# A change to a kernel

A Trainium2 kernel in raw Bass. Each change is traced through the code before it is run; then its result is given, and at the end why.

## The inputs

The reference program's inputs, by name, type and shape:

~~~text
x: float32 [8, 64, 512]
ctx_1024: float32 [8, 1601, 256]
L0_xattn_Wq: float32 [512, 2048]
L0_xattn_Wk: float32 [256, 2048]
L0_xattn_Wv: float32 [256, 2048]
L0_xattn_Wo: float32 [2048, 512]
L0_xattn_gq: float32 [128]
L0_xattn_gk: float32 [128]
L0_attn_w_attn: float32 [512, 1536]
L0_attn_b_attn: float32 [1536]
L0_attn_w_proj: float32 [512, 512]
L0_attn_b_proj: float32 [512]
L0_ffn_w_gate_up: float32 [4096, 512]
L0_ffn_w_proj: float32 [512, 2048]
~~~

## The kernel

This version passes the check below. Parts that the changes do not touch are left out, as marked.

~~~python
import itertools
from contextlib import ExitStack
import concourse.bass as bass
import numpy as np
from concourse import mybir
F32 = mybir.dt.float32
F32R = mybir.dt.float32r
BF16 = mybir.dt.bfloat16
ALU = mybir.AluOpType
ACT = mybir.ActivationFunctionType
AX_X = mybir.AxisListType.X
P = 128
BANK = 512
# ... lines 14 to 16 left out
        self.nc, self.at, self.end = nc, start, end
    def take(self, name, shape, dt=F32):
        size = int(np.prod(shape[1:])) * mybir.dt.size(dt)
        size = -(-size // 32) * 32
        assert self.at + size <= self.end, (name, self.at, size, self.end)
        t = self.nc.alloc_sbuf_tensor_at(name, shape, dt, offset=self.at)
        self.at += size
        return t
def products(pe, dst, l_hi, l_lo, r_hi, r_lo, first, last):
    pe.matmul(dst, l_hi, r_hi, start=first, stop=False)
    pe.matmul(dst, l_hi, r_lo, start=False, stop=False)
    return pe.matmul(dst, l_lo, r_hi, start=False, stop=last)
def low_part(dve, lo, src, hi):
    return dve.tensor_tensor(lo, src, hi.bitcast(F32), ALU.subtract)
def perceiver_block(nc, x, ctx, ctxT, wq, wk, wkT, wv, wo, gq, gk, w_attn, b_qk, b_v, w_proj, b_proj,
                    wguT, wpT, out):
    B, TQ, DM = x.shape
    TK, CD = ctx.shape[1], ctx.shape[2]
    HD = gq.shape[0]
    H = wq.shape[1] // HD
    NT = B * TQ
    MT = NT // P
    KD = DM // P
    KC = CD // P
    HQ = H * TQ
    GH = BANK // HD
    NG = H // GH
    TT = -(-TK // P)
    SH = 16
    SD = DM // SH
    FF = wpT.shape[0]
    FT = FF // P
    NJ = FF // BANK
    NQK = 2 * DM // P
# ... lines 51 to 54 left out
    with ExitStack() as whole:
# ... lines 56 to 58 left out
        def bank(i, n=1):
            return ps[:, i * BANK:(i + n) * BANK]
# ... lines 61 to 67 left out
        ident = lasting.take("ident", [P, P])
        neg_half = lasting.take("neg_half", [P, 16])
        resid = lasting.take("resid", [P, MT, DM])
        gain = lasting.take("gain", [P, 1])
        gk_col = lasting.take("gk_col", [P, 1])
# ... lines 73 to 92 left out
        work = Region(nc, keys_end, top)
# ... lines 94 to 113 left out
        N = len(tiles)
        PART = 8
        LAST = (B - 1) * TT
# ... lines 117 to 133 left out
        work = Region(nc, keys_end, top)
# ... lines 135 to 178 left out
        pc_hi0 = value_work.take("pc_hi0", [P, KC, B, TQ], F32R)
# ... lines 180 to 182 left out
        assert value_work.at == w_at
# ... lines 184 to 187 left out
        pc_lo = value_work.take("pc_lo", [P, NH3, KC, B, TQ], F32R)
        attn_end = keys_end + 102 * KIB
        assert value_work.at <= attn_end
        attn_weights = Region(nc, attn_end, top)
        wa_hi = attn_weights.take("wa_hi", [P, 2, KD, BANK], F32R)
        wa_lo = attn_weights.take("wa_lo", [P, 2, KD, BANK], F32R)
# ... lines 194 to 206 stand in the diff
        bias_qk = work.take("bias_qk", [P, NQK])
        mask = work.take("mask", [P, TQ])
        mask_b = work.take("mask_b", [P, TQ])
        row_max = work.take("row_max", [P, 2, SH])
        row_scale = work.take("row_scale", [P, 2, SH])
        p_diag = work.take("p_diag", [P, 2, SH, P])
        pT = work.take("pT", [P, 4, BANK])
        wa_raw3 = work.take("wa_raw3", [P, KD, BANK])
        over = Region(nc, lasting_end, keys_end)
        w_bf = over.take("w_bf", [P, 3 * NJ, 4, BANK], BF16)
        wa_raw2 = over.take("wa_raw2", [P, KD, BANK])
        over_pc_raw0 = pc_raw0[:].rearrange("p b k n -> p (b k n)").rearrange("p (k n) -> p k n", k=2 * KD)
        wa_raw = (over_pc_raw0[:, 0:KD], over_pc_raw0[:, KD:2 * KD], wa_raw2[:], wa_raw3[:])
# ... lines 220 to 226 stand in the diff
        hT_hi = work.take("hT_hi", [P, 2, BANK], F32R)
        hT_lo = work.take("hT_lo", [P, 2, BANK], F32R)
        h_sq = work.take("h_sq", [P, 2, BANK])
        sq_sum = work.take("sq_sum", [P, BANK])
# ... lines 231 to 257 left out
        consts = sem("consts")
# ... lines 259 to 301 left out
        w_bf_in = sem("w_bf_in")
        wa_hi_done, wa_lo_done = sem("wa_hi_done"), sem("wa_lo_done")
        mask_done = sem("mask_done")
        x1_done = sem("x1_done")
        qk_mm, qk_biased = sem("qk_mm"), sem("qk_biased")
        v_mm, v_biased = sem("v_mm"), sem("v_biased")
        causal_mm, causal_scaled, causal_max, causal_shift, causal_exped = (
            sem("causal_mm"), sem("causal_scaled"), sem("causal_max"), sem("causal_shift"), sem("causal_exped"))
        causal_sum, causal_rec, diag_top, diag_low = (
            sem("causal_sum"), sem("causal_rec"), sem("diag_top"), sem("diag_low"))
        pT_turned, pT_copied, attend_mm = sem("pT_turned"), sem("pT_copied"), sem("attend_mm")
        aT_hi_done, aT_lo_done, biased = sem("aT_hi_done"), sem("aT_lo_done"), sem("biased")
        proj_mm, x2_done = sem("proj_mm"), sem("x2_done")
        wide_dve, wide_act, wide_pool = sem("wide_dve"), sem("wide_act"), sem("wide_pool")
# ... lines 316 to 339 left out
        def context_before(u):
            if u in EARLY_CN.values():
                return None
            return max(v for v in range(u) if v not in EARLY_CN.values() and v % 3 == u % 3) if u >= 3 else None
# ... lines 344 to 355 left out
        for f in range(FT):
            j, fc = f // 4, f % 4
            if fc == 0:
# ... lines 359 to 364 stand in the diff
            pe.wait_ge(wide_act, i + 1)
            pe.wait_ge(wide_pool, 3 * min(i + 1, 2) + 2 * late)
            if late:
                pe.wait_ge(wide_dve, late)
        GATE_BANKS, UP_BANKS = (0, 6), (1, 7)
        Q_BANKS, T_BANKS, F_BANKS = (7, 0, 1), (2, 3), (4, 5, 6)
        NQT = NG * MT
        WK_STEPS = (1, 3, 5, 7, 8, 10, 11, 13)
# ... lines 373 to 379 stand in the diff
        PW = BANK // P
        HPB = SH // 4
        width = GH * TQ
        def pe_program(pe):
            for m in range(MT):
                if m == 0:
                    pe.wait_ge(consts, 3)
# ... lines 387 to 389 left out
                for k in range(KD):
                    t = pe.transpose(bank(m % 2)[:, k * P:(k + 1) * P], q_n[:, m % 2, k * P:(k + 1) * P], ident[:])
# ... lines 392 to 405 left out
            def key_bank(s, g):
                kb, cols, i = g % 2, slice(g * BANK, (g + 1) * BANK), s % 4
# ... lines 408 to 412 left out
                for k in range(KC):
                    done = products(pe, bank(kb), cT_hi[:, i, k], cT_lo[:, i, k],
# ... lines 415 to 417 left out
            for n in range(NQT + 3):
                g, m = divmod(n, MT)
                if n < NQT:
                    cols = slice(m * P, (m + 1) * P)
# ... lines 422 to 427 left out
                    for k in range(KD):
                        if m == 0:
                            pe.wait_ge(wq_lo_done, KD * g + k + 1)
                        done = products(pe, bank(Q_BANKS[n % 3]), xT_hi[:, k, cols], xT_lo[:, k, cols],
# ... lines 432 to 451 left out
            def scores(s, half):
# ... lines 453 to 461 left out
                for k in range(KC):
                    done = products(pe, bank(S_BANK + half), cT_hi[:, i, k], cT_lo[:, i, k],
# ... lines 464 to 466 left out
            def denominators(v):
# ... lines 468 to 474 left out
                for half in range(2):
# ... lines 476 to 480 left out
                    done = pe.matmul(dst, ones[0:n], lo[:, hh], start=False, stop=v == N - 1)
# ... lines 482 to 484 left out
            def weighted_context(v, c2):
# ... lines 486 to 501 left out
                for half in range(2):
                    hh = slice(half * BANK, (half + 1) * BANK)
                    done = products(pe, bank(first + c2 * 2 + half), c_hi[:, cc], c_lo[:, cc], hi[:, hh], lo[:, hh], t == 0 or v == LAST + PART,
                                    t == TT - 1 or v == LAST + PART - 1)
                if c2 == 1 and v == LAST + PART:
                    done = denominators(v)
                done.then_inc(av_mm, 1)
            def last_context():
# ... lines 510 to 515 left out
                for half in range(2):
                    hh = slice(half * BANK, (half + 1) * BANK)
                    for c2 in range(KC):
                        cc = slice(c2 * P, (c2 + 1) * P)
                        done = products(pe, bank(PART_AV_BANK + c2 * 2 + half), c_hi[:, cc], c_lo[:, cc], hi[:, hh],
# ... lines 521 to 547 left out
            def value(head, b0, b1):
# ... lines 549 to 557 left out
                for k in range(KC):
                    sums_hi, sums_lo = (pc[:, b0:b1].rearrange("p b q -> p (b q)") for pc in (pc_hi[i][:, k], pc_lo[:, i, k]))
                    done = products(pe, bank(bk)[:, b0 * TQ:b1 * TQ], wv_hi[:, i, k], wv_lo[:, i, k], sums_hi, sums_lo,
# ... lines 561 to 563 left out
            def value_output(m, heads):
                cols = slice(m * P, (m + 1) * P)
                pe.wait_ge(oT_lo_done, heads[-1] + 1)
                pe.wait_ge(wo_lo_done, heads[-1] + 1)
                if heads[0] == 0 and O_BANK + m == PART_SUM_BANK + 1:
                    pe.wait_ge(sum_refined, 2 * (B - 1) + 3)
                for hd in heads:
                    done = products(pe, bank(O_BANK + m), oT_hi[:, hd % NH3, cols], oT_lo[:, hd % NH3, cols],
                                    wo_hi[:, hd % NH4], wo_lo[:, hd % NH4], hd == 0, hd == H - 1)
                if heads[-1] == H - 1:
                    done.then_inc(o_done, 1)
                elif len(heads) == 1 and m == MT - 1:
                    done.then_inc(wo_mm, 1)
            value(0, 0, B - 1)
            value(0, B - 1, B)
            value(1, 0, B)
            for head in range(H - NH3):
                for m in range(MT):
# ... lines 582 to 589 stand in the diff
                    pe.wait_ge(ln_lo, MT + m - 1)
                for k in range(KD):
                    t = pe.transpose(bank(2 + m % 2)[:, k * P:(k + 1) * P], normed[:, m % 2, k * P:(k + 1) * P],
                                     ident[:])
                t.then_inc(ln_turned, 1)
            def qk_chunk(m0, j):
                n, jj, i = j // PW, j % PW, QK_CHUNKS.index((m0, j))
                ws, toks = slice(jj * P, (jj + 1) * P), slice(m0 * P, (m0 + 2) * P)
                if j == 0:
                    pe.wait_ge(ln_lo, MT + m0 + 2)
                    pe.wait_ge(wa_lo_done, 2 * KD)
                if i < 2:
# ... lines 602 to 608 stand in the diff
                for k in range(KD):
# ... lines 610 to 628 stand in the diff
                    pe.wait_ge(ln_lo, MT + MT)
                else:
                    pe.wait_ge(causal_scaled, 4 * m)
                for j in range(HPB):
                    for r in range(4):
                        rows = slice(r * SD, (r + 1) * SD)
                        for half in range(2):
                            tk = slice(m * P + half * TQ, m * P + (half + 1) * TQ)
# ... lines 637 to 684 stand in the diff
                    pe.wait_ge(causal_scaled, 4 * MT)
                if m >= 2:
                    pe.wait_ge(ln_lo, 2 * MT + m - 1)
                for k in range(KD):
                    t = pe.transpose(bank(2 + m % 2)[:, k * P:(k + 1) * P], normed[:, m % 2, k * P:(k + 1) * P],
# ... lines 690 to 721 stand in the diff
                if f % 4 == 0:
# ... lines 723 to 729 stand in the diff
                if f == 0 and m0 == 2:
                    pe.wait_ge(ln_lo, 2 * MT + MT)
                if f == 1:
                    if up:
                        pe.wait_ge(x2_done, MT)
                    else:
                        pe.wait_ge(aT_lo_done, MT)
                if f >= 2:
                    if up:
                        pe.wait_ge(h_done, f - 1)
                    else:
                        pe.wait_ge(silu_done, f - 1)
                for k in range(KD):
                    pe.matmul(bank(bk)[:, toks], wt[:, blk, k, ws], zT_hi[:, k, toks], start=k == 0, stop=False)
                    done = pe.matmul(bank(bk)[:, toks], wt[:, blk, k, ws], zT_lo[:, k, toks],
                                     start=False, stop=k == KD - 1)
                if m1 == MT:
                    done.then_inc(up_mm if up else gate_mm, 1)
            def down(f):
# ... lines 749 to 751 left out
                for m in range(MT):
                    cols = slice(m * P, (m + 1) * P)
                    dst, w = bank(2 + m), wt[:, 3 * (f // 4) + 2, f % 4]
                    if f == 0:
                        if m < 2:
                            pe.wait_ge(ln_lo, 2 * MT + MT)
                        else:
                            pe.wait_ge(pT_copied, 4 * MT)
                    pe.matmul(dst, hT_hi[:, f % 2, cols], w, start=f == 0, stop=False)
                    done = pe.matmul(dst, hT_lo[:, f % 2, cols], w, start=False, stop=f == FT - 1)
                    if m == MT - 1 or f == FT - 1:
                        done.then_inc(down_mm, 1)
# ... lines 764 to 771 stand in the diff
                gate_or_up(f, 1, 2 if f < 2 else 0, MT)
                if f > 0:
                    down(f - 1)
# ... lines 775 to 777 left out
            for m in range(MT):
                cols = slice(m * P, (m + 1) * P)
                pe.matmul(bank(7)[:, m:m + 1], sq_sum[:, cols], ones_col[:], start=True, stop=False)
                done = pe.matmul(bank(7)[:, m:m + 1], h_sq[:, (FT - 1) % 2, cols], ones_col[:], start=False, stop=True)
            done.then_inc(ssq_mm, 1)
            down(FT - 1)
        def dve_program(dve):
            def stats(m, first, r):
                i = r * MT + m
                dve.wait_ge(*first)
                dve.bn_stats(stat[:, m, 0:6], resid[:, m, :]).then_inc(ln_stat, 1)
# ... lines 789 to 796 left out
            def low_turned(m, bk, hi, lo, r):
                cols = slice(m * P, (m + 1) * P)
                dve.wait_ge(ln_hi, r * MT + m + 1)
                low_part(dve, lo[:, :, cols], bank(bk).rearrange("p (k t) -> p k t", k=KD),
                         hi[:, :, cols]).then_inc(ln_lo, 1)
# ... lines 802 to 809 left out
            def low_wk(i):
                k, cols = i // NG, slice(i % NG * BANK, (i % NG + 1) * BANK)
# ... lines 812 to 840 left out
            for n in range(NQT + 3):
                g, m = divmod(n, MT)
                if n >= 3:
# ... lines 844 to 846 left out
                    cols = slice(mi * P, (mi + 1) * P)
# ... lines 848 to 1149 left out
            def low_wa(n, k):
                i = [(0, 0), (1, 0), (0, 1), (1, 1), (0, 2), (1, 2), (0, 3), (1, 3)].index((n, k)) \
                    if n < 2 else n * KD + k
                dve.wait_ge(wa_hi_done, i + 1)
                low_part(dve, wa_lo[:, n % 2, k], wa_raw[n][:, k], wa_hi[:, n % 2, k]).then_inc(wa_lo_done, 1)
# ... lines 1155 to 1164 left out
            for head in range(H):
                dve.wait_ge(oT_hi_done, head + 1)
                low_part(dve, oT_lo[:, head % NH3], bank(value_bank(head)), oT_hi[:, head % NH3]).then_inc(oT_lo_done, 1)
# ... lines 1168 to 1171 left out
                if head + 2 < H:
                    low_head_weights(head + 2)
                    low_pc(head + 2)
                if head == 1:
# ... lines 1176 to 1186 stand in the diff
                    dve.wait_ge(ln_turned, MT + m - 1)
                norm(m, normed[:, m % 2, :], 1)
            def value_bias(m):
                dve.wait_ge(v_mm, m + 1)
                if m == 0:
                    dve.wait_ge(bias_in[1], 16)
                dve.tensor_tensor(v_nat[:, m], bank(6 + m % 2), bias_v[:], ALU.add).then_inc(v_biased, 1)
            def causal_shifted(m):
                i = m % 2
                dve.wait_ge(causal_mm, m + 1)
                if m == 0:
                    dve.wait_ge(mask_done, 1)
                if m >= 2:
                    dve.wait_ge(diag_top, m - 1)
                    dve.wait_ge(diag_low, m - 1)
                for r in range(4):
                    dve.scalar_tensor_tensor(
                        out=sc[:, i].rearrange("p (j r) k -> p r j k", r=4)[:, r],
                        in0=bank(r)[:, 0:HPB * TQ].rearrange("p (j k) -> p j k", j=HPB),
                        scalar=float(SD) ** -0.5,
                        in1=mask[:].unsqueeze(1).broadcast_to([P, HPB, TQ]),
                        op0=ALU.mult, op1=ALU.add).then_inc(causal_scaled, 1)
# ... lines 1209 to 1221 stand in the diff
                    dve.wait_ge(consts, 12)
                if m >= 2:
# ... lines 1224 to 1287 stand in the diff
                dve.wait_ge(up_mm, f + 1)
                if f >= 2:
                    dve.wait_ge(h_squared, f - 1)
                dve.tensor_tensor(hT[:, i], silu[:, i], bank(UP_BANKS[i]), ALU.mult).then_inc(h_done, 1)
# ... lines 1292 to 1299 stand in the diff
            dve.tensor_scalar(h_rstd[:], bank(7)[:, 0:MT], 1.0 / FF, FFN_EPS, ALU.mult, ALU.add).then_inc(h_var, 1)
            dve.wait_ge(h_rstd_done, 1)
            for m in range(MT):
                dve.wait_ge(down_mm, FT - 1 + m + 1)
                dve.scalar_tensor_tensor(out=y_out[:, m], in0=bank(2 + m), scalar=h_rstd[:, m:m + 1],
                                         in1=resid[:, m, :], op0=ALU.mult, op1=ALU.add).then_inc(y_done, 1)
        def act_program(act):
            act.preload_act_table_set("natural_log_exp_and_others")
            def high_turned(m, bk, hi, r):
                act.wait_ge(ln_turned, r * MT + m + 1)
                act.copy(hi[:, :, m * P:(m + 1) * P], bank(bk).rearrange("p (k t) -> p k t", k=KD)).then_inc(ln_hi, 1)
            def high_wq(g, k):
# ... lines 1312 to 1315 left out
                act.copy(wq_hi[:, g % 2, k], wq_raw[:, g % 2, k]).then_inc(wq_hi_done, 1)
# ... lines 1317 to 1323 left out
            def high_wk(i):
                k, cols = i // NG, slice(i % NG * BANK, (i % NG + 1) * BANK)
# ... lines 1326 to 1402 left out
            def key_square(s, g):
# ... lines 1404 to 1412 left out
                for h in range(GH):
                    head = bank(g % 2)[0:n, h * HD:(h + 1) * HD]
                    done = act.activation(head, head, ACT.Square, accum_out=k_sum[0:n, i, g * GH + h:g * GH + h + 1])
# ... lines 1416 to 1586 left out
            for head in range(H):
# ... lines 1588 to 1590 left out
                act.copy(oT_hi[:, head % NH3], bank(value_bank(head))).then_inc(oT_hi_done, 1)
                if head + 2 < H:
# ... lines 1593 to 1595 left out
                if head >= 3 * GH:
                    for n in range(2):
                        high_wa(n, head - 3 * GH)
# ... lines 1599 to 1604 stand in the diff
                    act.wait_ge(bias_in[0], 16)
                act.activation(qkT[:, j, m0 * P:(m0 + 2) * P], bank(QK_BANKS[m0 // 2][j % 4])[:, 0:2 * P],
                               ACT.Identity, bias=bias_qk[:, j:j + 1]).then_inc(qk_biased, 1)
            def widen(blk, k):
                if blk == 0:
                    act.wait_ge(w_bf_in, 16)
                act.copy(wt[:, blk, k], w_bf[:, blk, k]).then_inc(wide_act, 1)
            for m in range(2):
                high_turned(m, 2 + m % 2, yT_hi, 1)
            for j in range(NQK // 2):
                qk_bias(0, j)
            for m in range(2, MT):
                high_turned(m, 2 + m % 2, yT_hi, 1)
            for j in range(NQK // 2, NQK):
# ... lines 1619 to 1621 left out
            causal_exp(0)
            qk_bias(2, 2)
            qk_bias(2, 3)
            for j in range(NQK // 2, NQK):
                if j < NQK // 2 + 2:
# ... lines 1627 to 1663 stand in the diff
                act.activation(silu[:, i], bank(GATE_BANKS[i]), ACT.Silu).then_inc(silu_done, 1)
                act.wait_ge(h_done, f + 1)
                if f >= 2:
                    act.wait_ge(down_mm, f - 1)
                act.copy(hT_hi[:, i], hT[:, i]).then_inc(h_hi_done, 1)
# ... lines 1669 to 1675 stand in the diff
            pool.memset(ident[:], 0.0).then_inc(consts, 1)
            pool.memset(neg_half[:], -0.5).then_inc(consts, 1)
            pool.wait_ge(consts, 1)
            pool.affine_select(out=ident[:], in_=ident[:], compare_op=ALU.not_equal, fill=1.0, base=0,
                               pattern=[[-1, P]], channel_multiplier=1).then_inc(consts, 1)
            pool.memset(group_ones[:], 0.0).then_inc(consts, 1)
            pool.wait_ge(consts, 4)
            for g in range(P // GROUP):
                gs = slice(g * GROUP, (g + 1) * GROUP)
                pool.memset(group_ones[gs, gs], 1.0).then_inc(consts, 1)
            pool.wait_ge(consts, 6)
            pool.memset(ones_col[:], 1.0).then_inc(consts, 1)
            def inverse_root(m, r):
                pool.wait_ge(ln_stat, 3 * (r * MT + m + 1))
                pool.tensor_tensor(stat[:, m, 7:8], stat[:, m, 7:8], neg_half[:, 0:1], ALU.pow).then_inc(ln_rstd, 1)
# ... lines 1691 to 1746 left out
            for m in range(MT):
                inverse_root(m, 1)
            def diagonal_low(m):
                i, hp = m % 2, slice(TQ, P)
                pool.wait_ge(causal_rec, m + 1)
                if m == 0:
                    pool.wait_ge(biased, MT)
                    pool.wait_ge(consts, 12)
                if m >= 2:
                    pool.wait_ge(pT_turned, 4 * (m - 1))
                pool.tensor_tensor(p_diag[hp, i, :, hp], sc[hp, i], row_scale[hp, i].unsqueeze(2).broadcast_to(
                    [TQ, SH, TQ]), ALU.mult).then_inc(diag_low, 1)
            def widen(blk, slots):
                for k in slots:
                    pool.tensor_scalar(wt[:, blk, k], w_bf[:, blk, k], 1.0, 0.0, ALU.mult, ALU.add).then_inc(
                        wide_pool, 1)
            for m in range(MT):
                if m == 0:
# ... lines 1765 to 1787 stand in the diff
                    pool.tensor_scalar(sq_sum[:], h_sq[:, 0], 1.0, 0.0, ALU.mult, ALU.add).then_inc(h_sq_added, 1)
# ... lines 1789 to 1795 stand in the diff
            pool.tensor_tensor(h_rstd[:], h_rstd[:], neg_half[:, 0:MT], ALU.pow).then_inc(h_rstd_done, 1)
        def sp_program(sp):
            def load_wq(g):
# ... lines 1799 to 1810 left out
            for m in range(MT):
                sp.dma_start(resid[:, m, :], x_rows[m * P:(m + 1) * P, :]).then_inc(x_in[m], 16)
# ... lines 1813 to 1975 left out
~~~

## The check

Each version is built for the chip and then run in the instruction-level simulator with its race detector on. The run must end, and the outputs must be finite and agree with the reference within bounds. A version can fail by a data race, a semaphore race, a deadlock, NaN or inf, wrong values, a read of memory that it has not written, or a refusal by the build. The simulator fills memory that was never written with NaN and refuses most reads of bytes that still belong to an earlier tile. The race detector takes semaphore waits and drains, with what follows from them, as order. Queue order serves between TensorE's matmuls and transposes, except in the row-tile case below; on another engine it does not order a compute instruction's write after an earlier compute instruction's read, whatever the distance. It also counts as data races, when nothing orders them, two engines on one PSUM bank and 32-partition quadrant, reads included; two matmuls from different row tiles of one tiling mode into one bank and quadrant; and two Pool instructions in which different Q7 cores both read or both write the same 16 partitions, the cores being counted from each operand's start partition. A wait on an engine's compute instruction covers its earlier compute instructions. Most reads of SBUF or PSUM bytes last written under another tensor's name are refused, padding included.

## Change 1, to the kernel above

~~~diff
--- before.py
+++ after.py
@@ -194,13 +194,13 @@
         normed = attn_weights.take("normed", [P, 2, DM])
         work = Region(nc, keys_end, attn_end)
         yT_hi = work.take("yT_hi", [P, KD, NT], F32R)
+        sc = work.take("sc", [P, 2, SH, TQ])
+        yT_lo_at = work.at
         yT_lo = work.take("yT_lo", [P, KD, NT], F32R)
-        qkT_at = work.at
         qkT = work.take("qkT", [P, NQK, NT])
         v_nat = work.take("v_nat", [P, MT, DM])
         aT_hi = work.take("aT_hi", [P, KD, NT], F32R)
         aT_lo = work.take("aT_lo", [P, KD, NT], F32R)
-        sc = work.take("sc", [P, 2, SH, TQ])
         assert value_work.at <= work.at
         bias_v = work.take("bias_v", [P, DM])
         bias_o = work.take("bias_o", [P, DM])
@@ -220,7 +220,7 @@
         work = Region(nc, keys_end, top)
         zT_hi = work.take("zT_hi", [P, KD, NT], F32R)
         zT_lo = work.take("zT_lo", [P, KD, NT], F32R)
-        assert work.at == qkT_at
+        assert work.at == yT_lo_at
         wt = work.take("wt", [P, 3 * NJ, 4, BANK], F32R)
         silu = work.take("silu", [P, 2, BANK])
         hT = work.take("hT", [P, 2, BANK])
@@ -359,6 +359,11 @@
                 widen_order.append(3 * j + 2)
             elif fc < 3 and j + 1 < NJ:
                 widen_order.append(3 * (j + 1) + fc - 1)
+        def late_block(f):
+            j, fc = f // 4, f % 4
+            if fc == 0:
+                return 3 * j + 2 if f > 0 else None
+            return 3 * (j + 1) + fc - 1 if fc < 3 and j + 1 < NJ else None
         def widen_done(pe, blk):
             i = widen_order.index(blk)
             late = max(i - 1, 0)
@@ -373,7 +378,8 @@
         S_BANK, AV_BANK, PART_AV_BANK, PART_SUM_BANK, O_BANK = 2, 4, 0, 6, 4
         WHOLE = 2
         QK_BANKS = ((0, 1, 4, 5), (4, 5, 6, 7))
-        A_BANKS = (6, 0)
+        A_BANKS, OUT_BANKS = (6, 0), (1, 7)
+        BY_HEADS = (1, 3)
         QK_CHUNKS = [(m0, j) for m0 in (0, 2) for j in range(NQK)]
         def value_bank(head):
             return AV_BANK if head == 0 else (head + 1) % 2
@@ -582,8 +588,10 @@
                     value_output(m, [head])
                 for h in (2,) if head == 0 else (3, 4) if head == 1 else (head + 3,):
                     value(h, 0, B)
-            for m, heads in ((0, (13, 14)), (1, (13, 14)), (0, (15,)), (1, (15,)), (2, (13, 14, 15)), (3, (13, 14, 15))):
-                value_output(m, heads)
+            for m in range(2):
+                value_output(m, (13, 14))
+                value_output(m, (15,))
+            value_output(2, (13, 14, 15))
             def y_turn(m):
                 pe.wait_ge(ln_norm, MT + m + 1)
                 if m >= 2:
@@ -602,7 +610,9 @@
                     pe.wait_ge(oT_lo_done, H - i)
                 elif i < 4:
                     pe.wait_ge(x1_done, i - 1)
-                elif m0 == 2 and j in (2, 3):
+                elif m0 == 2 and j < 2:
+                    pe.wait_ge(qk_biased, i - 1)
+                elif m0 == 2 and j < 4:
                     pe.wait_ge(x1_done, j + 1)
                 else:
                     pe.wait_ge(qk_biased, i - 3)
@@ -610,19 +620,21 @@
                     done = products(pe, bank(QK_BANKS[m0 // 2][j % 4])[:, 0:2 * P], wa_hi[:, n, k, ws], wa_lo[:, n, k, ws],
                                     yT_hi[:, k, toks], yT_lo[:, k, toks], k == 0, k == KD - 1)
                 done.then_inc(qk_mm, 1)
-            def values(m):
+            def values(m, parts):
                 bk = 6 + m % 2
                 cols = slice(m * P, (m + 1) * P)
-                if m == 0:
-                    pe.wait_ge(wa_lo_done, 3 * KD)
-                if m < 2:
-                    pe.wait_ge(qk_biased, 2 * NQK)
-                else:
-                    pe.wait_ge(v_biased, m - 1)
-                for k in range(KD):
+                if parts[0] == 0:
+                    if m == 0:
+                        pe.wait_ge(wa_lo_done, 3 * KD)
+                    if m < 2:
+                        pe.wait_ge(qk_biased, 2 * NQK - 1 + m)
+                    else:
+                        pe.wait_ge(v_biased, m - 1)
+                for k in parts:
                     done = products(pe, bank(bk), yT_hi[:, k, cols], yT_lo[:, k, cols], wa_hi[:, 0, k], wa_lo[:, 0, k],
                                     k == 0, k == KD - 1)
-                done.then_inc(v_mm, 1)
+                if parts[-1] == KD - 1:
+                    done.then_inc(v_mm, 1)
             def causal_scores(m):
                 pe.wait_ge(qk_biased, NQK if m < 2 else 2 * NQK)
                 if m == 0:
@@ -637,48 +649,48 @@
                             dst = ps[half * TQ:(half + 1) * TQ, r * BANK + j * TQ:r * BANK + (j + 1) * TQ]
                             done = pe.matmul(dst, qkT[rows, j, tk], qkT[rows, NQK // 2 + j, tk], start=True, stop=True)
                 done.then_inc(causal_mm, 1)
-            def attend(m):
-                for step in range(5):
-                    if step < 4:
-                        g, tb = step, 4 + step % 2
-                        if step == 0:
-                            pe.wait_ge(diag_top, m + 1)
-                            pe.wait_ge(diag_low, m + 1)
-                        if m == 0 and step < 2:
-                            pe.wait_ge(qk_biased, 2 * NQK)
-                        else:
-                            pe.wait_ge(pT_copied, 4 * m + step - 1)
-                        for h in range(4):
-                            t = pe.transpose(bank(tb)[:, h * P:(h + 1) * P], p_diag[:, m % 2, 4 * g + h, :], ident[:])
-                        t.then_inc(pT_turned, 1)
-                    if step >= 1:
-                        g = step - 1
-                        pe.wait_ge(pT_copied, 4 * m + g + 1)
-                        if g == 0:
-                            pe.wait_ge(v_biased, max(m + 1, MT - 1))
-                            if m == 1:
-                                pe.wait_ge(causal_scaled, 4 * MT)
-                            elif m > 1:
-                                pe.wait_ge(aT_lo_done, m - 1)
-                        for h in range(4):
-                            head = 4 * g + h
-                            done = pe.matmul(
-                                bank(A_BANKS[m % 2])[h * SD:(h + 1) * SD, g * P:(g + 1) * P],
-                                v_nat[:, m, head * SD:(head + 1) * SD], pT[:, g, h * P:(h + 1) * P],
-                                start=True, stop=True)
-                        done.then_inc(attend_mm, 1)
-            def output(m):
+            def p_turn(m, g):
+                if g == 0:
+                    pe.wait_ge(diag_top, m + 1)
+                    pe.wait_ge(diag_low, m + 1)
+                if m == 0 and g < 2:
+                    pe.wait_ge(qk_biased, 2 * NQK)
+                else:
+                    pe.wait_ge(pT_copied, 4 * m + g - 1)
+                for h in range(4):
+                    t = pe.transpose(bank(4 + g % 2)[:, h * P:(h + 1) * P], p_diag[:, m % 2, 4 * g + h, :], ident[:])
+                t.then_inc(pT_turned, 1)
+            def attend(m, g):
+                pe.wait_ge(pT_copied, 4 * m + g + 1)
+                if g == 0:
+                    pe.wait_ge(v_biased, max(m + 1, MT - 1))
+                    if m == 1:
+                        pe.wait_ge(causal_scaled, 4 * MT)
+                    elif m > 1:
+                        pe.wait_ge(aT_lo_done, m - 1)
+                for h in range(4):
+                    head = 4 * g + h
+                    done = pe.matmul(
+                        bank(A_BANKS[m % 2])[h * SD:(h + 1) * SD, g * P:(g + 1) * P],
+                        v_nat[:, m, head * SD:(head + 1) * SD], pT[:, g, h * P:(h + 1) * P],
+                        start=True, stop=True)
+                done.then_inc(attend_mm, 1)
+            def output(m, parts):
                 cols = slice(m * P, (m + 1) * P)
-                pe.wait_ge(aT_lo_done, m + 1)
-                if m == 0:
-                    pe.wait_ge(wa_lo_done, 4 * KD)
-                    pe.wait_ge(v_biased, MT)
-                else:
-                    pe.wait_ge(x2_done, m)
-                for k in range(KD):
-                    done = products(pe, bank(7), aT_hi[:, k, cols], aT_lo[:, k, cols], wa_hi[:, 1, k], wa_lo[:, 1, k],
-                                    k == 0, k == KD - 1)
-                done.then_inc(proj_mm, 1)
+                if parts[0] == 0:
+                    pe.wait_ge(aT_lo_done, m + 1)
+                    if m == 0:
+                        pe.wait_ge(wa_lo_done, 4 * KD)
+                        pe.wait_ge(causal_scaled, 4 * MT)
+                    elif m == 1:
+                        pe.wait_ge(v_biased, MT)
+                    else:
+                        pe.wait_ge(x2_done, m - 1)
+                for k in parts:
+                    done = products(pe, bank(OUT_BANKS[m % 2]), aT_hi[:, k, cols], aT_lo[:, k, cols],
+                                    wa_hi[:, 1, k], wa_lo[:, 1, k], k == 0, k == KD - 1)
+                if parts[-1] == KD - 1:
+                    done.then_inc(proj_mm, 1)
             def z_turn(m):
                 pe.wait_ge(ln_norm, 2 * MT + m + 1)
                 if m == 0:
@@ -690,32 +702,57 @@
                                      ident[:])
                 t.then_inc(ln_turned, 1)
             y_turn(0)
+            value_output(3, (13, 14))
             y_turn(1)
+            value_output(3, (15,))
             for j in range(NQK // 2):
                 qk_chunk(0, j)
             y_turn(2)
             y_turn(3)
             for j in range(NQK // 2, NQK):
                 qk_chunk(0, j)
+            qk_chunk(2, 0)
             causal_scores(0)
-            for j in range(NQK // 2):
+            for j in range(1, NQK // 2):
                 qk_chunk(2, j)
             causal_scores(1)
             for j in range(NQK // 2, NQK):
                 qk_chunk(2, j)
-            values(0)
+            every = range(KD)
+            values(0, every)
             causal_scores(2)
-            values(1)
-            values(2)
+            values(1, every)
             causal_scores(3)
-            values(3)
-            for m in range(MT):
-                attend(m)
-                if m >= 1:
-                    output(m - 1)
-                if m >= 2:
-                    z_turn(m - 2)
-            output(MT - 1)
+            values(2, every)
+            p_turn(0, 0)
+            p_turn(0, 1)
+            values(3, (0, 1))
+            attend(0, 0)
+            p_turn(0, 2)
+            attend(0, 1)
+            p_turn(0, 3)
+            values(3, (2,))
+            attend(0, 2)
+            attend(0, 3)
+            for m in range(1, MT):
+                p_turn(m, 0)
+                p_turn(m, 1)
+                if m == 1:
+                    values(3, (3,))
+                else:
+                    output(m - 2, (2, 3))
+                attend(m, 0)
+                p_turn(m, 2)
+                attend(m, 1)
+                p_turn(m, 3)
+                if m == MT - 1:
+                    z_turn(0)
+                output(m - 1, (0, 1))
+                attend(m, 2)
+                attend(m, 3)
+            output(MT - 2, (2, 3))
+            z_turn(1)
+            output(MT - 1, every)
             def gate_or_up(f, up, m0, m1):
                 bk, blk = (UP_BANKS if up else GATE_BANKS)[f % 2], 3 * (f // 4) + up
                 ws, toks = slice(f % 4 * P, (f % 4 + 1) * P), slice(m0 * P, m1 * P)
@@ -723,7 +760,7 @@
                     widen_done(pe, blk)
                 if f == 0 and m0 == 0:
                     if up:
-                        pe.wait_ge(causal_scaled, 4 * MT)
+                        pe.wait_ge(x2_done, MT - 1)
                     else:
                         pe.wait_ge(aT_lo_done, MT)
                     pe.wait_ge(ln_lo, 2 * MT + 2)
@@ -764,8 +801,8 @@
             gate_or_up(0, 0, 0, 2)
             z_turn(MT - 2)
             gate_or_up(0, 1, 0, 2)
+            gate_or_up(1, 0, 0, 2)
             z_turn(MT - 1)
-            gate_or_up(1, 0, 0, 2)
             gate_or_up(1, 1, 0, 2)
             for f in range(FT):
                 gate_or_up(f, 0, 2 if f < 2 else 0, MT)
@@ -1176,11 +1213,12 @@
                     divide_parts(2)
                     divide_parts(3)
                 if head >= 3 * GH:
-                    for n in range(2):
+                    for n in range(2 if head < H - 1 else 1):
                         low_wa(n, head - 3 * GH)
             def add_value_output(m):
                 dve.wait_ge(o_done, m + 1)
                 dve.tensor_tensor(resid[:, m, :], resid[:, m, :], bank(O_BANK + m), ALU.add).then_inc(x1_done, 1)
+            def y_stats(m):
                 stats(m, (x1_done, m + 1), 1)
             def y_normalise(m):
                 if m >= 2:
@@ -1209,13 +1247,17 @@
                 dve.wait_ge(causal_scaled, 4 * (m + 1))
                 dve.tensor_reduce(row_max[:, i], sc[:, i], AX_X, ALU.max).then_inc(causal_max, 1)
                 dve.wait_ge(causal_max, m + 1)
-                dve.tensor_tensor(sc[:, i], sc[:, i], row_max[:, i].unsqueeze(2).broadcast_to([P, SH, TQ]),
-                                  ALU.subtract).then_inc(causal_shift, 1)
+                if m in BY_HEADS:
+                    dve.tensor_scalar(row_max[:, i], row_max[:, i], -1.0, None, ALU.mult).then_inc(causal_shift, 1)
+                else:
+                    dve.tensor_tensor(sc[:, i], sc[:, i], row_max[:, i].unsqueeze(2).broadcast_to([P, SH, TQ]),
+                                      ALU.subtract).then_inc(causal_shift, 1)
             def causal_probs(m):
                 i, hp = m % 2, slice(0, TQ)
                 dve.wait_ge(causal_exped, m + 1)
-                dve.tensor_reduce(row_scale[:, i], sc[:, i], AX_X, ALU.add).then_inc(causal_sum, 1)
-                dve.wait_ge(causal_sum, m + 1)
+                if m not in BY_HEADS:
+                    dve.tensor_reduce(row_scale[:, i], sc[:, i], AX_X, ALU.add).then_inc(causal_sum, 1)
+                    dve.wait_ge(causal_sum, m // 2 + 1)
                 dve.reciprocal(row_scale[:, i], row_scale[:, i]).then_inc(causal_rec, 1)
                 dve.wait_ge(causal_rec, m + 1)
                 if m == 0:
@@ -1224,64 +1266,79 @@
                     dve.wait_ge(pT_turned, 4 * (m - 1))
                 dve.tensor_tensor(p_diag[hp, i, :, hp], sc[hp, i], row_scale[hp, i].unsqueeze(2).broadcast_to(
                     [TQ, SH, TQ]), ALU.mult).then_inc(diag_top, 1)
+            def low_aT(m):
+                cols = slice(m * P, (m + 1) * P)
+                dve.wait_ge(aT_hi_done, m + 1)
+                low_part(dve, aT_lo[:, :, cols], bank(A_BANKS[m % 2]).rearrange("p (k t) -> p k t", k=KD),
+                         aT_hi[:, :, cols]).then_inc(aT_lo_done, 1)
             def output(m):
                 dve.wait_ge(proj_mm, m + 1)
                 dve.wait_ge(biased, m + 1)
-                dve.tensor_tensor(resid[:, m, :], resid[:, m, :], bank(7), ALU.add).then_inc(x2_done, 1)
+                dve.tensor_tensor(resid[:, m, :], resid[:, m, :], bank(OUT_BANKS[m % 2]), ALU.add).then_inc(x2_done, 1)
+            def z_stats(m):
                 stats(m, (x2_done, m + 1), 2)
             def z_normalise(m):
                 if m >= 2:
                     dve.wait_ge(ln_turned, 2 * MT + m - 1)
                 norm(m, normed[:, m % 2, :], 2)
-            dve.wait_ge(consts, 14)
-            dve.tensor_copy(mask[TQ:P], mask_b[TQ:P]).then_inc(mask_done, 1)
             add_value_output(0)
+            y_stats(0)
             add_value_output(1)
             y_normalise(0)
+            y_stats(1)
+            low_wa(1, KD - 1)
             y_normalise(1)
+            low_turned(0, 2, yT_hi, yT_lo, 1)
             add_value_output(2)
-            low_turned(0, 2, yT_hi, yT_lo, 1)
             low_turned(1, 3, yT_hi, yT_lo, 1)
+            y_stats(2)
             add_value_output(3)
+            y_stats(3)
             y_normalise(2)
             y_normalise(3)
             low_turned(2, 2, yT_hi, yT_lo, 1)
             low_turned(3, 3, yT_hi, yT_lo, 1)
+            dve.wait_ge(consts, 14)
+            dve.tensor_copy(mask[TQ:P], mask_b[TQ:P]).then_inc(mask_done, 1)
             causal_shifted(0)
             causal_probs(0)
             for k in range(KD):
                 low_wa(2, k)
             causal_shifted(1)
             value_bias(0)
+            causal_shifted(2)
             causal_probs(1)
             value_bias(1)
-            causal_shifted(2)
             value_bias(2)
+            causal_shifted(3)
+            causal_probs(2)
             for k in range(KD):
                 low_wa(3, k)
+            low_aT(0)
             value_bias(3)
-            causal_shifted(3)
-            for m in range(MT):
-                if m + 2 < MT:
-                    causal_probs(m + 2)
-                dve.wait_ge(aT_hi_done, m + 1)
-                cols = slice(m * P, (m + 1) * P)
-                low_part(dve, aT_lo[:, :, cols], bank(A_BANKS[m % 2]).rearrange("p (k t) -> p k t", k=KD),
-                         aT_hi[:, :, cols]).then_inc(aT_lo_done, 1)
-                if m >= 2:
-                    z_normalise(m - 2)
-                if m >= 1:
-                    output(m - 1)
-                if m >= 3:
-                    low_turned(m - 3, 2 + (m - 3) % 2, zT_hi, zT_lo, 2)
-            z_normalise(MT - 2)
-            low_turned(MT - 3, 2 + (MT - 3) % 2, zT_hi, zT_lo, 2)
-            output(MT - 1)
-            z_normalise(MT - 1)
-            low_turned(MT - 2, 2 + (MT - 2) % 2, zT_hi, zT_lo, 2)
-            low_turned(MT - 1, 2 + (MT - 1) % 2, zT_hi, zT_lo, 2)
+            low_aT(1)
+            output(0)
+            causal_probs(3)
+            z_stats(0)
+            low_aT(2)
+            z_normalise(0)
+            output(1)
+            z_stats(1)
+            z_normalise(1)
+            low_turned(0, 2, zT_hi, zT_lo, 2)
+            low_aT(3)
+            output(2)
+            z_stats(2)
+            low_turned(1, 3, zT_hi, zT_lo, 2)
+            z_normalise(2)
+            output(3)
+            z_stats(3)
+            low_turned(2, 2, zT_hi, zT_lo, 2)
+            z_normalise(3)
+            low_turned(3, 3, zT_hi, zT_lo, 2)
             dve.wait_ge(proj_mm, MT)
             dve.wait_ge(attend_mm, 4 * MT)
+            dve.tensor_copy(wt[:, 2, 0], w_bf[:, 2, 0]).then_inc(wide_dve, 1)
             for f in range(FT):
                 i = f % 2
                 dve.wait_ge(silu_done, f + 1)
@@ -1292,8 +1349,7 @@
                 dve.wait_ge(h_hi_done, f + 1)
                 dve.wait_ge(h_done, f + 1)
                 low_part(dve, hT_lo[:, i], hT[:, i], hT_hi[:, i]).then_inc(h_lo_done, 1)
-                fc = f % 4
-                blk = 3 * (f // 4) + 2 if fc == 0 else 3 * (f // 4 + 1) + fc - 1 if fc < 3 and f // 4 + 1 < NJ else None
+                blk = late_block(f)
                 if blk is not None:
                     dve.tensor_copy(wt[:, blk, 0], w_bf[:, blk, 0]).then_inc(wide_dve, 1)
             dve.wait_ge(ssq_mm, 1)
@@ -1599,6 +1655,14 @@
             def causal_exp(m):
                 act.wait_ge(causal_shift, m + 1)
                 act.activation(sc[:, m % 2], sc[:, m % 2], ACT.Exp).then_inc(causal_exped, 1)
+            def causal_exp_heads(m, heads):
+                act.wait_ge(causal_shift, m + 1)
+                for h in heads:
+                    row = sc[:, m % 2, h]
+                    done = act.activation(row, row, ACT.Exp, bias=row_max[:, m % 2, h:h + 1],
+                                          accum_out=row_scale[:, m % 2, h:h + 1])
+                if heads[-1] == SH - 1:
+                    done.then_inc(causal_exped, 1)
             def qk_bias(m0, j):
                 act.wait_ge(qk_mm, QK_CHUNKS.index((m0, j)) + 1)
                 if (m0, j) == (0, 0):
@@ -1627,37 +1691,55 @@
                     high_wa(2, 2 * (j - NQK // 2))
                     high_wa(2, 2 * (j - NQK // 2) + 1)
                 qk_bias(2, j)
-            causal_exp(1)
             for k in range(KD):
                 high_wa(3, k)
+            causal_exp_heads(1, range(SH))
             causal_exp(2)
-            for m in range(MT):
-                for g in range(4):
-                    act.wait_ge(pT_turned, 4 * m + g + 1)
-                    if m > 0:
-                        act.wait_ge(attend_mm, 4 * (m - 1) + g + 1)
-                    act.copy(pT[:, g], bank(4 + g % 2)).then_inc(pT_copied, 1)
-                if m == 0:
-                    causal_exp(3)
-                if m + 2 == MT - 1:
-                    act.activation(gk_col[:], gain[:], ACT.Silu)
+            def copy_turned(m, g):
+                act.wait_ge(pT_turned, 4 * m + g + 1)
+                if m > 0:
+                    act.wait_ge(attend_mm, 4 * (m - 1) + g + 1)
+                act.copy(pT[:, g], bank(4 + g % 2)).then_inc(pT_copied, 1)
+            def high_aT(m):
                 act.wait_ge(attend_mm, 4 * (m + 1))
                 act.copy(aT_hi[:, :, m * P:(m + 1) * P], bank(A_BANKS[m % 2]).rearrange("p (k t) -> p k t", k=KD)).then_inc(
                     aT_hi_done, 1)
-                if m >= 2:
-                    if m == 2:
-                        act.wait_ge(causal_mm, MT)
-                    widen(m - 2, 1)
-                if m >= 3:
-                    act.wait_ge(v_mm, MT)
-                    high_turned(m - 3, 2 + (m - 3) % 2, zT_hi, 2)
-            high_turned(MT - 3, 2 + (MT - 3) % 2, zT_hi, 2)
-            high_turned(MT - 2, 2 + (MT - 2) % 2, zT_hi, 2)
-            high_turned(MT - 1, 2 + (MT - 1) % 2, zT_hi, 2)
+            for g in range(4):
+                copy_turned(0, g)
+            causal_exp_heads(3, range(0, 4))
+            high_aT(0)
+            copy_turned(1, 0)
+            copy_turned(1, 1)
+            causal_exp_heads(3, range(4, 8))
+            copy_turned(1, 2)
+            copy_turned(1, 3)
+            causal_exp_heads(3, range(8, 12))
+            high_aT(1)
+            copy_turned(2, 0)
+            copy_turned(2, 1)
+            causal_exp_heads(3, range(12, 16))
+            act.activation(gk_col[:], gain[:], ACT.Silu)
+            copy_turned(2, 2)
+            copy_turned(2, 3)
+            high_aT(2)
+            copy_turned(3, 0)
+            copy_turned(3, 1)
+            act.wait_ge(v_mm, MT)
+            widen(0, 1)
+            copy_turned(3, 2)
+            copy_turned(3, 3)
+            high_turned(0, 2, zT_hi, 2)
+            high_aT(3)
+            act.wait_ge(causal_mm, MT)
+            widen(1, 1)
+            high_turned(1, 3, zT_hi, 2)
+            widen(2, 2)
+            high_turned(2, 2, zT_hi, 2)
+            high_turned(3, 3, zT_hi, 2)
             act.wait_ge(proj_mm, MT)
             act.wait_ge(attend_mm, 4 * MT)
             for f in range(FT):
-                i, fc = f % 2, f % 4
+                i = f % 2
                 act.wait_ge(gate_mm, f + 1)
                 if f >= 2:
                     act.wait_ge(h_done, f - 1)
@@ -1669,7 +1751,7 @@
                 if f >= 2:
                     act.wait_ge(h_sq_added, f - 1)
                 act.activation(h_sq[:, i], hT[:, i], ACT.Square).then_inc(h_squared, 1)
-                blk = 3 * (f // 4) + 2 if fc == 0 else 3 * (f // 4 + 1) + fc - 1 if fc < 3 and f // 4 + 1 < NJ else None
+                blk = late_block(f)
                 if blk is not None:
                     widen(blk, 2)
         def pool_program(pool):
@@ -1765,23 +1847,22 @@
                     pool.wait_ge(ln_lo, MT + MT)
                     pool.wait_ge(bias_in[2], 16)
                 pool.tensor_tensor(resid[:, m, :], resid[:, m, :], bias_o[:], ALU.add).then_inc(biased, 1)
-            diagonal_low(0)
-            for m in range(MT):
-                if m + 1 < MT:
-                    diagonal_low(m + 1)
-                if m >= 2:
-                    pool.wait_ge(diag_low, min(m + 2, MT))
-                    inverse_root(m - 2, 2)
-                    if m == 2:
-                        pool.wait_ge(causal_mm, MT)
-                        pool.wait_ge(w_bf_in, 16)
-                    widen(m - 2, (0, 2, 3))
-            inverse_root(MT - 2, 2)
-            inverse_root(MT - 1, 2)
+            for m in range(3):
+                diagonal_low(m)
+            pool.wait_ge(v_mm, MT)
+            pool.wait_ge(w_bf_in, 16)
+            widen(0, (0, 2, 3))
+            diagonal_low(3)
+            inverse_root(0, 2)
+            pool.wait_ge(causal_mm, MT)
+            widen(1, (0, 2, 3))
+            inverse_root(1, 2)
+            widen(2, (1, 3))
+            inverse_root(2, 2)
+            inverse_root(3, 2)
             pool.wait_ge(proj_mm, MT)
             pool.wait_ge(attend_mm, 4 * MT)
             for f in range(FT):
-                fc = f % 4
                 if f < FT - 1:
                     pool.wait_ge(h_squared, f + 1)
                 if f == 0:
@@ -1789,7 +1870,7 @@
                 elif f < FT - 1:
                     pool.wait_ge(h_sq_added, f)
                     pool.tensor_tensor(sq_sum[:], sq_sum[:], h_sq[:, f % 2], ALU.add).then_inc(h_sq_added, 1)
-                blk = 3 * (f // 4) + 2 if fc == 0 else 3 * (f // 4 + 1) + fc - 1 if fc < 3 and f // 4 + 1 < NJ else None
+                blk = late_block(f)
                 if blk is not None:
                     widen(blk, (1, 3))
             pool.wait_ge(h_var, 1)
~~~

### Trace

1. Hunks in order.
- 194: `sc` moves between `yT_hi` and `yT_lo`; `yT_lo_at` replaces `qkT_at`.
- 220: `wt` now starts at `yT_lo_at`.
- 359: helper `late_block`.
- 373: `OUT_BANKS = (1, 7)`, `BY_HEADS = (1, 3)`.
- 582: `value_output(3, ...)` moves between the `y_turn` calls.
- 602: `qk_chunk(2, j<2)` waits `qk_biased >= i - 1`.
- 610 to 757: `values` and `output` split into parts, `attend` into `p_turn` and `attend`; new PE order.
- 723, 764: first up matmul waits `x2_done`; gate order.
- 1176 to 1349: DVE splits off stats, negates `row_max`, reorders, widens `wt[:, 2, 0]` early.
- 1599 to 1751: ACT per-head Exp with `accum_out`, early `widen(2, 2)`.
- 1765 to 1870: Pool reordered, early widens.

2. Constants. `[TQ, SH, TQ]` on `hp = slice(TQ, P)` gives TQ = 64. The KD transposes in one bank and `for k in (0,1),(2,),(3,)` give KD = 4, DM = 512, NQK = 8. MT = 4, NT = 512, H = 16, SH = 16.

3. Layout from `keys_end`, in KiB. `yT_hi` 0-8, `sc` (2·16·64·4 bytes) 8-16, `yT_lo` 16-24, `qkT` 24-40, `v_nat` 40-48, `aT_hi` 48-56, `aT_lo` 56-64. The total stays 64, so the assertion on `value_work.at` is unchanged. `zT_hi` 0-8 and `zT_lo` 8-16 end at 16, which equals `yT_lo_at`. Blocks of `wt` are 8 KiB: block 0 over `yT_lo`, blocks 1 and 2 over `qkT`, block 3 over `v_nat`. `zT_lo` lies over `sc`.

4. Are the early widens ordered after the old readers? Block 0: Pool and ACT wait `v_mm >= MT`, which follows every PE read of `yT_lo`. Blocks 1 and 2: both wait `causal_mm >= MT`, the last reads of `qkT`. The DVE copy of `wt[:, 2, 0]` follows `proj_mm >= MT`. Counts for block 2 (i = 2, late = 1): `wide_act` 3, `wide_pool` 3+3+2 = 8, `wide_dve` 1, all supplied. Later blocks follow the waits on `proj_mm` and `attend_mm`.

5. `zT_lo` over `sc`. `low_turned(0, 2, zT_hi, zT_lo, 2)` waits `ln_hi >= 9`, from ACT's `high_turned(0, 2, zT_hi, 2)`. Before it ACT ran `copy_turned(3, 3)`, behind `pT_turned >= 16`, behind PE's waits `diag_top >= 4` and `diag_low >= 4`. These are the last reads of `sc`, so this chain orders them. `zT_hi` over `yT_hi` follows ACT's `v_mm >= MT`.

6. `sc` over value-phase bytes. `causal_shifted(0)` waits `causal_mm >= 1`, which PE issues after every `value_output`. The readers of the low parts are covered through PE's waits on `oT_lo_done`. The offsets inside `value_work` are in omitted lines. `y_turn(0)` now precedes `value_output(3, ...)`, so `yT_hi` columns are written while the `oT` and `wo` slots may still be read. Whether they overlap cannot be formed from the printed lines.

7. `qk_chunk`. i = 8 (bank 4) last served i = 6, so `qk_biased >= 7` is needed and `i - 1` = 7. i = 9 (bank 5) last served i = 7 and waits 8. j = 2, 3 use banks 6, 7 with `x1_done` 3, 4. `values(0)` uses bank 6, last chunk i = 14, and waits 15. `values(1)` uses bank 7 and waits 16. Each wait matches the last reader of its bank.

8. Bank 6: `values(2)`, then `attend(0, 0)` waits `v_biased >= 3`. Bank 7: `values(3)` is open across `attend(0, ·)` in bank 6 and transposes in banks 4 and 5, so no other `start` clears its bits. `output(1)` waits `v_biased >= 4`, `output(3)` waits `x2_done >= 2`. Bank 1: `output(0)` waits `causal_scaled >= 16`, `output(2)` waits `x2_done >= 1`, and the first up matmul waits `x2_done >= 3`, the read of `output(2)`. Banks close.

9. Deadlock trace around tile 1. DVE `low_aT(0)` needs `high_aT(0)`, which comes after `causal_exp_heads(3, 0..3)`. That needs `causal_shift >= 4`, given earlier by DVE's `causal_shifted(3)`. That call needs `diag_top >= 2` (its own `causal_probs(1)`) and Pool's `diag_low >= 2`. `value_bias(3)` needs `values(3, (3,))`, after `p_turn(1, 0)` and `p_turn(1, 1)`, which need `pT_copied` 3 and 4. Pool's `diagonal_low(2)` needs `pT_turned >= 4` and `causal_rec >= 3`. `p_turn(3, 0)` needs `diag_top >= 4`: `causal_probs(3)` follows DVE `output(0)`, whose parts (2, 3) are issued in trip m = 2, before `p_turn(3, 0)`. `causal_exped >= 4` comes after `copy_turned(2, 1)`, also in trip 2. `z_turn(0)` needs `z_normalise(0)` after `low_aT(2)`, supplied in trip 2. `z_turn(1)` precedes PE `output(3)`; DVE's `low_turned(1)` precedes DVE `output(3)`. No cycle appears.

10. Semaphore counts. `causal_sum` is raised only for m = 0, 2, and `m // 2 + 1` gives 1, 2. `causal_exped` is raised in order 0, 1, 2, 3 on ACT, for m = 3 on heads 12..15. `causal_shift` is raised once per m.

11. The negation. `row_max` is written by the reduce, `causal_max >= m + 1` is awaited, then it is negated. ACT reads it as `bias` after `causal_shift`. For m = 3 the write of `row_max[:, 1]` must follow ACT's reads for m = 1: `diag_top >= 2` follows `causal_exped >= 2`. The value is exp(sc − max), and its free-dim sum is the same denominator.

12. `accum_out` into `row_scale[:, 1]`. For m = 3 the earlier readers are `causal_probs(1)` and `diagonal_low(1)`. DVE waited on both (`diag_top`, `diag_low >= 2`) before raising `causal_shift` to 4. `reciprocal` follows `causal_exped`, carried by the last head and covering earlier ones. The 16 heads write disjoint rows. An Exp with a pointer bias and accumulator is a form the Trainium skill (ScalarE activation tables) describes as working alike for any table.

13. Slot 0 for `causal_shifted(2)`, now before `causal_probs(1)`, waits `diag_top`, `diag_low >= 1`; banks 0-3 are freed for `causal_scores(3)` by `causal_scaled >= 12`. `causal_scores(0)` on banks 0, 1 waits `qk_biased >= 8`; on banks 2, 3 it waits `ln_lo >= 8`.

14. Removed waits. Pool dropped `diag_low >= min(m + 2, MT)` before `inverse_root`. Pool neighbours are now `widen`, `diagonal_low(3)`, `inverse_root(0, 2)`. `diagonal_low` works on partitions 64-127 from start 64, so cores 0-3 there, while `widen` and `inverse_root` use cores 4-7 for those partitions. `inverse_root(0, 2)` waits only `ln_stat >= 27`, that is `z_stats(0)`. Its chain: `causal_probs(3)` waits `pT_turned >= 8`, and DVE `output(0)` waits `proj_mm >= 1`, after `p_turn(2, 0)`, so `diag_low >= 3`. `diag_low >= 4` is awaited by PE only in `p_turn(3, 0)`, which nothing before `z_stats(0)` depends on. So `diagonal_low(3)` is unordered with `inverse_root(0, 2)`.

15. Does that count? The check lists two Pool instructions in which different Q7 cores both read or both write the same 16 partitions. `diagonal_low(3)` reads and writes partitions 64-79 with core 0; the next instruction reads `stat` and writes it on those partitions with core 4. The passing code placed the `diag_low` wait directly before each `inverse_root`, covering every issued `diagonal_low`, and no shared tensor links the two. The Trainium skill (GPSIMD Engine Reference) states that consecutive Pool instructions form no barrier between cores. Likewise `widen(0, ...)` before `diagonal_low(3)` has no `wide_pool` wait; `diagonal_low(2)` before `widen(0)` is covered only to `diag_low >= 2` through `v_mm >= 4`.

16. Weighing. Banks, counts, values and progress close. The Pool queue holds three unordered neighbour pairs with different cores on partitions 64-127, on every schedule; `diagonal_low(2)` against `widen(0)` comes first. The doubt is whether the rule needs shared bytes. The forecast is a data race.

Verdict before the run: it fails with a data race (chance of passing: 30 in 100).

### Result

The version failed with a data race.

~~~text
RaceCondition: Serialization hazard (Pool instruction with Q7 core 0 reading SBUF partitions 64-79 then Pool instruction with Q7 core 4 reading SBUF partitions 64-79): the earlier instruction is Pool instruction #76 and engine Pool is only synchronized with Pool instructions through #75 when the current instruction issues; two Q7 cores both reading, or both writing, the same 16 SBUF partitions at the same time can corrupt data and hang the Pool engine (seen on trn2 hardware). Make the Pool engine wait for the earlier instruction's completion before it issues the current one.
Earlier instruction:
I-17924 :  PL TensorTensor wait:S[pT_turned]>=4 out=[dt.float32@p_diag_143_set+262208:[[4096, 64], [128, 16], [1, 64]]] in=[dt.float32@sc_130_set+131072:[[2048, 64], [1, 1024]], dt.float32@row_scale_142_set+2048:[[32, 64], [1, 16], [0, 64]]] op=AluOpType.mult  update:S[diag_low]++1
Current instruction:
I-17927 :  PL TensorScalarPtr wait:S[w_bf_in]>=16 out=[dt.float32r@wt_150_set:[[24576, 128], [1, 512]]] in=[dt.bfloat16@w_bf_146_set:[[24576, 128], [1, 512]], 1, 0] op0=AluOpType.mult reverse0=False op1=AluOpType.add reverse1=False apply_transpose=False is_tensor_scalar_addr=False is_scalar_tensor_tensor=False is_tensor_tensor_scan=False negate_second_output=False  update:S[wide_pool]++1
~~~

## Trying a fix

Step 16's first pair is the fault: `diagonal_low(2)` is instruction #76, `wide_pool` slot 0 follows it, and Pool is ordered only through #75. Step 14's other two pairs need the same cure: completion waits on `diag_low` 3, `wide_pool` 3 and `diag_low` 4.

~~~diff
--- before.py
+++ after.py
@@ -1852,6 +1852,9 @@
             pool.wait_ge(v_mm, MT)
             pool.wait_ge(w_bf_in, 16)
+            pool.wait_ge(diag_low, 3)
             widen(0, (0, 2, 3))
+            pool.wait_ge(wide_pool, 3)
             diagonal_low(3)
+            pool.wait_ge(diag_low, MT)
             inverse_root(0, 2)
             pool.wait_ge(causal_mm, MT)
~~~

Each switch between start partitions 64 and 0 now has a completion wait. Three diagonals raise `diag_low` to 3, three slots raise `wide_pool` to 3, and the fourth diagonal gives 4. All producers precede their wait on Pool, so no cycle is added. Later Pool work starts at partition 0. The main remaining risk is a hidden fault elsewhere, such as `yT_hi` written early over value-phase bytes. Chance of passing: 77 in 100.

The patched version passed the check.

The run confirms that the three waits together clear the reported pair and that the check finds no second fault behind it; the patched version was not run on a chip. It cures the fault, keeps the change's order of work, and gives up the overlap of neighbouring Pool instructions at the three switches. No run tested the waits on `wide_pool` 3 and `diag_low` 4 alone. The forecast's risk about `yT_hi` guessed at left-out offsets; the check found nothing there.

## Why change 1 failed

The rule comes from the check and the message: two Q7 cores must not both read, or both write, the same 16 partitions unordered, whatever the tensors. In the kernel before the change, `pool.wait_ge(diag_low, min(m + 2, MT))` stood between the diagonals issued so far and the `inverse_root` and `widen` of that trip; the change removed it.

The message says that this can corrupt data and hang the Pool engine, as seen on trn2. The Trainium skill (GPSIMD Engine Reference) states that consecutive Pool instructions are no barrier between cores.

The trace in hindsight. Steps 14 to 16 decided it, and step 16 ranked the reported pair first. The message settles step 16's doubt: shared bytes are not needed. The other two Pool pairs each receive a wait in the patched version.

Step 14's 27 is the printed wait `3 * (r * MT + m + 1)` in `inverse_root`; only its match to `z_stats(0)` rests on `ln_stat` increments in left-out lines.

Step 15 is false in "directly before each `inverse_root`": in the passing kernel `inverse_root(MT - 2, 2)` and `inverse_root(MT - 1, 2)` stand after the loop with no `diag_low` wait directly before them, though the loop's earlier `diag_low >= 4` covers them. The forecast does not rest on this.

Step 6 left open an overlap that rests on left-out offsets; the patched version keeps those lines and passed.

To carry over. When Pool instructions are reordered or a Pool self-wait is removed, check each Pool instruction against every earlier one that is not yet ordered before it, neighbour or not. Where different cores, counted from each operand's start partition (64 against 0), both read or both write the same 16 partitions, the later instruction must be ordered after the earlier one's completion, by a wait on its semaphore, by a wait that covers it, through another engine's wait, or by an explicit drain on Pool, even when they share no tensor.
